# A change to a kernel

A Trainium2 kernel in raw Bass. Each change is traced through the code before it is run; then its result is given, and at the end why.

## The inputs

From the reference program:

~~~python
kernel_name = 'mk_gnn_preln_d1_gnn_r8_b86b4c'
_drawn_inputs = setup_inputs
def setup_inputs(seed: int=0):
    np.random.seed(seed)
    _w = jnp.asarray
    def _rec_inputs():
        import jax
        import jax.numpy as jnp
        _gk = jax.random.key(seed)
        x = -0.000202 + 1 * jax.random.normal(jax.random.fold_in(_gk, 1), (12500, 64), jnp.float32)
        src = jax.random.randint(jax.random.fold_in(_gk, 2), (400000,), 0, 12500, jnp.int32)
        dst = jax.random.randint(jax.random.fold_in(_gk, 3), (400000,), 0, 12500, jnp.int32)
        _o = jnp.argsort(dst, stable=True)
        src = src[_o]
        dst = dst[_o]
        return (x, src, dst)
    x, src, dst = _rec_inputs()
    def _L0_gnn_setup():
        import jax, jax.numpy as jnp
        import numpy as np
        N = 12500
        E = 150000
        D = 64
        L = 3
        key = jax.random.key(seed)
        ks = jax.random.split(key, 8)
        s = 1.0 / np.float32(np.sqrt(D))
        x = jax.random.normal(ks[0], (N, D), jnp.float32)
        edge_index = jax.random.randint(ks[1], (2, E), 0, N, dtype=jnp.int32)
        W1 = jax.random.normal(ks[2], (L, D, D), jnp.float32) * s
        b1 = jnp.zeros((L, D), jnp.float32)
        W2 = jax.random.normal(ks[3], (L, D, D), jnp.float32) * s
        b2 = jnp.zeros((L, D), jnp.float32)
        Wf = jax.random.normal(ks[4], (D, D), jnp.float32) * s
        bf = jnp.zeros((D,), jnp.float32)
        return {'x': x, 'edge_index': edge_index, 'W1': W1, 'b1': b1, 'W2': W2, 'b2': b2, 'Wf': Wf, 'bf': bf}
    _L0_gnn_all = _L0_gnn_setup()
    _L0_gnn_in = {k: v for k, v in _L0_gnn_all.items() if k in ('W1', 'b1', 'W2', 'b2', 'Wf', 'bf')}
    del _L0_gnn_all
    return {'x': x, 'src': src, 'dst': dst, 'L0_gnn_W1': _L0_gnn_in['W1'], 'L0_gnn_b1': _L0_gnn_in['b1'], 'L0_gnn_W2': _L0_gnn_in['W2'], 'L0_gnn_b2': _L0_gnn_in['b2'], 'L0_gnn_Wf': _L0_gnn_in['Wf'], 'L0_gnn_bf': _L0_gnn_in['bf']}
def setup_inputs(seed=0):
    import zlib
    import numpy as np
    out = dict(_drawn_inputs(seed))
    spreads = {'L0_gnn_b1': (0.0, 0.1), 'L0_gnn_b2': (0.0, 0.1), 'L0_gnn_bf': (0.0, 2.0)}
    factors = {'x': 119.276}
    for name, (base, spread) in spreads.items():
        noise = np.random.default_rng([zlib.crc32(name.encode()), seed]).standard_normal(out[name].shape)
        drawn = base * np.exp(spread * noise) if base else spread * noise
        out[name] = jnp.asarray(drawn.astype(out[name].dtype))
    for name, factor in factors.items():
        out[name] = (out[name] * factor).astype(out[name].dtype)
    return out
~~~

## The kernel

This version passes the check below. Parts that the changes do not touch are left out, as marked.

~~~python
from contextlib import ExitStack
import numpy as np
import concourse.bass as bass
from concourse import mybir
from concourse.alu_op_type import AluOpType as ALU
F32, F16, F8 = mybir.dt.float32, mybir.dt.float16, mybir.dt.float8e4
I32, U16, U8 = mybir.dt.int32, mybir.dt.uint16, mybir.dt.uint8
ACT = mybir.ActivationFunctionType
AX = mybir.AxisListType
ds = bass.ds
P = 128
N, D, L, E = 12500, 64, 3, 400000
# ... lines 13 to 33 left out
KG = 7
GROUPS = WT // KG
# ... lines 36 to 52 left out
PSLOTS = 2
LAG = 2
WR = 6
NB = 448
SBB = 4
SBC = NB * SBB
SBH = SBC // 2
# ... lines 60 to 67 left out
AHEAD = KG + 1
# ... lines 69 to 72 left out
FINISH = [(0, 4), (4, 3)]
# ... lines 74 to 84 left out
def gnn_kernel(nc, x, src, dst, W1, b1, W2, b2, Wf, bf, out):
    ctx = ExitStack()
    with ctx:
# ... lines 88 to 103 left out
        W1s = sb("W1s", [P, L, D], F32)
        W2s = sb("W2s", [D, L, D], F32)
        Wfs = sb("Wfs", [D, D], F32)
        W1b = sb("W1b", [P, L, P], F32)
# ... lines 108 to 128 left out
        counted_edges = sb("counted_edges", [P, 2, KG], F32)
# ... lines 130 to 143 left out
        def view(at, shape, dt, rows=P):
# ... lines 145 to 153 left out
        dst_t, at = view(0, [EC], I32, EP)
        src_t, at = view(at, [EC], I32, EP)
        pk, at = view(at, [FAN, 2 * GRAN], I32, EP)
        e1, at = view(at, [EC], I32, EP)
        e2, at = view(at, [EC], I32, EP)
        shift, at = view(at, [EP], F32, EP)
        firsts, at = view(at, [FAN], F32, EP)
        e4, at = view(at, [EC], I32, EP)
        halves_seen, at = view(at, [KT, 6], F32)
# ... lines 163 to 171 left out
        nodes = scrap.bitcast(F32)[0:EP, 0:KG * P]
        tops = firsts[:, 0:1]
        rises = scrap.bitcast(F32)[0:EP, KG * P + 2:KG * P + 2 + FAN + 1]
        sign_out = scrap[:, 2 * (KG * P + 4 + FAN + 1):][:, 0:2 * KG * FAN].rearrange("p (a k f) -> p a k f", a=2, k=KG)
        hot_r, at = view(0, [SLOTS, HW, P], F16)
        hot_c, at = view(at, [SLOTS, HW, CPITCH], F16)
        stage, at = view(at, [2, HBYTES // 2], U16)
        ctile, build_end = view(at, [2, HBYTES], U8)
        acc_high, at = view(build_end, [SB, 2, NB], F32)
        ring0, at = view(at, [RING0, CK * SBH], U8)
        spread, at = view(at, [WIDE, 2, CK * SBH], U8)
        win, at = view(at, [WR, 2 * WIN], I32)
# ... lines 184 to 190 left out
        zP, at = view(0, [SBC], F32)
        U, at = view(at, [SBH], F32)
        V, at = view(at, [SBH], F32)
        x_t, at = view(at, [SBT, D], F32)
        out_t, at = view(at, [SBT, D], F32)
        ring_last, at = view(at, [CK * SBH], U8)
# ... lines 197 to 202 left out
        tile_h, at = view(0, [D], F32)
        tile_agg, at = view(at, [D], F32)
        tile_x, at = view(at, [D], F32)
        tile_z, at = view(at, [D], F32)
        tile_hn, at = view(at, [D], F32)
        tile_m, at = view(at, [D], F32)
        zT_g, at = view(at, [P], F32, D)
        uT_g, at = view(at, [P], F32, D)
        hT_g, at = view(at, [P], F32, D)
        vT_g, at = view(at, [P], F32, D)
        e_dst, at = view(at, [1], I32)
        e_src, at = view(at, [1], I32)
        e_to, at = view(at, [1], I32)
        e_srcf, at = view(at, [1], F32)
        e_seen, at = view(at, [1], F32)
        e_msg, at = view(at, [D], F32)
        e_agg, at = view(at, [D], F32)
        e_diag, at = view(at, [P], F32)
        e_same, at = view(at, [P], F32)
        e_before, at = view(at, [P], F32)
        below, at = view(at, [P], F32)
        ps = ctx.enter_context(nc.psum_tensor("ps", [P, 8, 512], F32))
        s = {n: sem(n) for n in (
# ... lines 226 to 234 left out
            "low_unpacked", "counts_unpacked", "counts_used", "sums_kept", "sums_done", "sums_read", "u_done", "u_added", "u_kept", "own_done", "own_kept", "v_kept",
            "weights_turned", "weights_copied", "weights_multiplied", "weights_fused", "m_done", "m_kept", "x_again", "out_done", "out_made", "out_read", "out_stored",
# ... lines 237 to 252 left out
        def wait_alone(eng, semaphore, value):
            eng.wait_ge(semaphore, value)
            if not isinstance(value, int):
                eng.sem_inc(passed[{"SP": "sync", "Activation": "scalar", "PE": "tensor", "Pool": "gpsimd"}[eng.engine.name]], 1)
# ... lines 257 to 260 left out
        BOTH = (slice(0, 2 * EVENS), slice(2 * EVENS, KT))
# ... lines 262 to 279 left out
        def product(quarter):
            bank = 4 + 2 * (quarter % PSLOTS)
            return ps[:, bank:bank + 2, :].rearrange("p two n -> p (two n)").rearrange("p (c n) -> p c n", n=PITCH)
# ... lines 283 to 296 left out
        def fan(n):
            return ps[:, (n + 1) % 2 * 4:(n + 1) % 2 * 4 + 4, :].rearrange("p b n -> p (b n)").rearrange(
                "p (c n) -> p c n", n=256)[:, 0:KG, :]
        block = ctx.enter_context(nc.Block())
        @block.sync
        def _(sp):
            def edge_rows(a):
                return a.rearrange("(p c) -> p c", p=EP)
            for r in (slice(0, 112), slice(112, EP)):
                sp.dma_start(dst_t[r], edge_rows(dst)[r]).then_inc(s["dst_loaded"], 16)
            for r in (slice(0, 112), slice(112, EP)):
# ... lines 308 to 318 left out
            for half in range(2):
                sp.wait_ge(s["edges_packed"], half + 1)
                sp.wait_ge(s["columns_kept"], half + 1)
                words = slice(half * EC, (half + 1) * EC)
                for r in (slice(0, 112), slice(112, EP)):
# ... lines 324 to 342 left out
            def load_round(n):
                u, c = n // ROUND, n % ROUND
                if c == 0 and u % SB == 0:
                    for half in counts_stored:
                        sp.wait_ge(half, 64 * 2 * KG * (u // SB + 1))
# ... lines 348 to 385 left out
            def stretch_rows(a, st, piece, mine):
                lo, hi = X_PIECES[piece]
                place = st * KG + lo
# ... lines 389 to 395 left out
            def load_x(st):
                for piece in range(len(X_PIECES)):
                    frm, to = stretch_rows(x, st, piece, x_t)
                    sp.dma_start(to, frm).then_inc(s["x_again"], 16)
            def store_out(st):
                sp.wait_ge(s["out_made"], 2 * (st + 1))
                for piece in range(len(X_PIECES)):
                    to, frm = stretch_rows(out, st, piece, out_t)
                    sp.dma_start(to, frm).then_inc(s["out_stored"], 16)
# ... lines 405 to 445 left out
        def _(pool):
            nc.gpsimd.memset(msg[:, 2 * EVENS - 2:2 * EVENS, :], 0.0).then_inc(s["x_padded"], 1)
            nc.gpsimd.memset(ones[:], 1.0).then_inc(s["constants_made"], 1)
            for blocks in (W1b, W2b, Wfb):
                nc.gpsimd.memset(blocks[:], 0.0).then_inc(s["blocks_cleared"], 1)
            nc.gpsimd.iota(nodes, pattern=[[4 * P, KG], [2, P]], base=0, channel_multiplier=0,
# ... lines 452 to 473 left out
            for half in range(2):
                c = slice(half * FAN // 2, (half + 1) * FAN // 2)
                pool.wait_ge(s["columns_cut"], half + 1)
# ... lines 477 to 479 left out
            def gather(t):
                if t % KG == 0 or t < WR:
                    pool.wait_ge(s["starts_found"], t // KG + 1)
# ... lines 483 to 526 left out
        def _(dve):
# ... lines 528 to 533 left out
            def node_steps(n):
                places = range(n * KG, (n + 1) * KG)
# ... lines 536 to 547 left out
            for half in range(2):
                c, units = slice(half * EC // 2, (half + 1) * EC // 2), slice(half * FAN // 2, (half + 1) * FAN // 2)
# ... lines 550 to 558 left out
            def find_starts(n):
                t = slice(n * KG, (n + 1) * KG)
# ... lines 561 to 601 left out
            def make_hots(k):
                j, h, slot = k // HG, k % HG, k % SLOTS
                u, w = h // 2, slice(h % 2 * HW, (h % 2 + 1) * HW)
# ... lines 605 to 636 left out
            def judge_piece(n):
                if n == 0:
                    dve.wait_ge(s["batch_kept"], BUILD * QN)
                rows = row_edges[:, n * BUILD * QN // KG:(n + 1) * BUILD * QN // KG, :]
                v.tensor_reduce(counted_edges[:, 0, n:n + 1], rows, AX.XY, ALU.add)
                last = v.tensor_reduce(counted_edges[:, 1, n:n + 1], rows, AX.XY, ALU.max)
                if n == KG - 1:
                    link(last, dve)
            def judge():
                v.tensor_reduce(good[:, 0:1], counted_edges[:, 0, :], AX.X, ALU.add)
                link(v.tensor_reduce(good[:, 1:2], counted_edges[:, 1, :], AX.X, ALU.max), dve)
                link(v.tensor_scalar(good[:, 1:2], good[:, 1:2], NIBBLE - 1.0, None, ALU.is_le), dve)
            def find_peak(l, found, peaks):
                dve.wait_ge(s["peak_found"], found)
                v.tensor_reduce(scal[:, l, 0:1], peak[:, 0:peaks], AX.X, ALU.max).then_inc(s["peak_made"], 1)
            def make_scale(l):
                c = [scal[:, l, j:j + 1] for j in range(8)]
                if l:
                    dve.wait_ge(s["peak_shared"], l)
                else:
                    dve.wait_ge(s["peak_spread"], 1)
                    c[1] = ps[:, 2, P:P + 1]
                link(v.tensor_scalar(c[2], c[1], 2.0 ** -100, None, ALU.max), dve)
                link(v.tensor_scalar(c[3].bitcast(I32), c[2].bitcast(I32), 0x7F800000, None, ALU.bitwise_and), dve)
                link(v.reciprocal(c[4], c[3]), dve)
                link(v.tensor_scalar(c[6], c[3], 1.0 / SCALED / COUNT_UNIT, None, ALU.mult), dve)
                v.tensor_scalar(c[5], c[4], SCALED, None, ALU.mult).then_inc(s["scale_made"], 1)
            def lower_parts(l, n):
                t = slice(n * CK, (n + 1) * CK)
                dve.wait_ge(s["scale_made"], l + 1)
                dve.wait_ge(s["upper_made"], l * CH + n + 1)
                v.scalar_tensor_tensor(parts[:, t, D:P], msg[:, t, :], scal[:, l, 5:6], parts[:, t, 0:D], ALU.mult,
                                       ALU.subtract).then_inc(s["parts_made"], 1)
            def check_scale(l):
                dve.wait_ge(s["peak_found"], BLOCKS + l * 2 * SB)
                link(v.tensor_reduce(fits[:, l, 0:1], peak[:, EARLY_PEAKS[l]:2 * SB], AX.X, ALU.max), dve)
                link(v.tensor_scalar(fits[:, l, 1:2], fits[:, l, 0:1], scal[:, l, 5:6], SCALED_LIMIT, ALU.mult, ALU.is_le), dve)
            def unpack_tail(n):
                u, c = n // ROUND, n % ROUND
                dve.wait_ge(round_loaded[n % RING0], 16 * (n // RING0 + 1))
                if c == 0 and u > FUSED:
                    dve.wait_ge(s["counts_used"], u - FUSED)
                else:
                    dve.wait_ge(s["sums_done"], SBB * u)
                packed = ring0[:, n % RING0, :].bitcast(U16)
                v.tensor_scalar(spread[:, n % WIDE, 0, :].bitcast(U16), packed, 0x0F0F, None, ALU.bitwise_and)
                v.tensor_scalar(spread[:, n % WIDE, 1, :].bitcast(U16), packed, 4, 0x0F0F, ALU.logical_shift_right,
                                ALU.bitwise_and).then_inc(s["counts_unpacked"], 1)
            def unpack(sbase, l, c, after):
                g = sbase + (l - 1) * SB + after
                dve.wait_ge(counts_loaded[c % RING], (g * SLOT_LOADS[c % RING] + c // RING + 1) * 16)
                if c >= WIDE:
                    dve.wait_ge(s["counts_used"], used_before(g) + c - WIDE + 1)
                elif c == WIDE - 1:
                    dve.wait_ge(s["sums_done"], (UNITS + g) * SBB)
                else:
                    dve.wait_ge(s["counts_used"], used_before(g))
                packed = ring(c % RING).bitcast(U16)
                v.tensor_scalar(spread[:, c % WIDE, 0, :].bitcast(U16), packed, 0x0F0F, None, ALU.bitwise_and)
                v.tensor_scalar(spread[:, c % WIDE, 1, :].bitcast(U16), packed, 4, 0x0F0F, ALU.logical_shift_right,
                                ALU.bitwise_and).then_inc(s["counts_unpacked"], 1)
            def read_sums(l, i):
                g = i + l * SB
                for n, b in enumerate(BANKS):
                    dve.wait_ge(s["sums_done"], (UNITS - SB + g) * SBB + n + 1)
                    cols = slice(b * NB, (b + 1) * NB)
                    if l == 0:
                        if i == 0:
                            dve.wait_ge(s["sums_kept"], SBB * (UNITS - SB))
                        v.scalar_tensor_tensor(zP[:, cols], ps[:, b, 0:NB], scal[:, 0, 6:7], kept_sums(i, b), ALU.mult,
                                               ALU.add).then_inc(s["sums_read"], 1)
                    else:
                        v.tensor_scalar(zP[:, cols], ps[:, b, 0:NB], scal[:, l, 6:7], None, ALU.mult).then_inc(
                            s["sums_read"], 1)
            def add_own(l, i, b):
                g = i + l * SB
                if l:
                    dve.wait_ge(s["own_kept"], 2 * l * SB)
                else:
                    dve.wait_ge(s["hidden0_kept"], BLOCKS)
                dve.wait_ge(s["u_done"], g * 2 + b + 1)
                v.tensor_tensor(U[:, b * NB:(b + 1) * NB], ps[:, 4 + b, 0:NB], hT[:, ds(i * SBH + b * NB, NB)],
                                ALU.add).then_inc(s["u_added"], 1)
# ... lines 720 to 728 stand in the diff
                    dve.wait_ge(s["m_kept"], g * 2 + w + 1)
                    v.tensor_reduce(peak[:, ds(i * 2 + w, 1)], to, AX.XYZ, ALU.max,
                                    apply_absolute_value=True).then_inc(s["peak_found"], 1)
                else:
                    to, old = (a.rearrange("p (k w) d -> p k w d", w=2)[:, first:first + n, :, :] for a in (out_t, x_t))
                    if w == 0 and not (isinstance(i, int) and i == 0):
                        dve.wait_ge(s["out_stored"], 48 * i)
                    dve.wait_ge(s["x_again"], 48 * i + 48)
# ... lines 737 to 743 stand in the diff
                first = before[0] < l
                if l == 1 and first:
                    unpack(i, l, 1, 0)
                    finish(0, SB - 2, 0)
                    finish(0, SB - 2, 1)
                    lower_parts(1, 4)
                for c in range(1, CH):
                    if not (l == 1 and first and c == 1):
                        unpack(i, l, c, 0)
                    if c in (2, 3):
                        add_own(*before, c - 2)
                    if l == 1 and first and c + 4 < EARLY[1] + 2:
                        lower_parts(1, c + 4)
                    if l == L - 1 and first and c < 8:
                        judge_piece(c - 1)
                    if l == L - 1 and first and c == 10:
                        judge()
                    if c in (8, 9):
                        finish(*before, c - 8)
                        if last and c == 9 and l < L - 1:
                            find_peak(l + 1, BLOCKS + l * 2 * SB + EARLY_PEAKS[l + 1], EARLY_PEAKS[l + 1])
                        if first and c == 9:
                            lower_parts(l, CH - 2)
                            lower_parts(l, CH - 1)
                            check_scale(l)
                    if last and l < L - 1 and c >= 11:
                        if c == 11:
                            make_scale(l + 1)
                        for n in range(4 * (c - 11), min(4 * (c - 10), EARLY[l + 1] - 1)):
                            lower_parts(l + 1, n)
                if not (last and l == L - 1):
                    unpack(i, l, 0, 1)
                if last and l < L - 1:
                    lower_parts(l + 1, EARLY[l + 1] - 1)
            for k in range(BUILD * HG):
                j, h = k // HG, k % HG
                u = unit_of(j)
                make_hots(k)
                if k >= LAG:
                    turn_counts(k - LAG)
                if h == 0 and u >= 0:
                    unpack_low(ROUND * u + 1)
                if h == 1 and u >= 0:
                    unpack_high(ROUND * u)
                if h == 2 and u >= 0:
                    unpack_high(ROUND * u + 1)
                if h == 3 and 0 <= unit_of(j + 1) < FUSED:
                    unpack_low(ROUND * unit_of(j + 1))
                if k >= 3 and k % 2 == 1 and k // 2 - 1 < BLOCKS:
                    keep_message(k // 2 - 1)
                if k == SCALE_AT - 1:
                    find_peak(0, BLOCKS, BLOCKS)
                if k == SCALE_AT:
                    dve.wait_ge(s["peak_turned"], 1)
                    v.tensor_reduce(scal[0:1, 0, 7:8], ps[0:1, 2, 0:P], AX.X, ALU.max).then_inc(s["peak_row"], 1)
                if k == SCALE_AT + 1:
                    make_scale(0)
                for n in parts_at(k - 2):
                    lower_parts(0, n)
                if k == FUSE_AT + 2:
                    dve.wait_ge(s["weights_fused"], 1)
                    v.tensor_tensor(bf_last[:], bfrow[:], ps[:, 2, 3 * P + L:3 * P + L + D], ALU.add).then_inc(
                        s["weights_fused"], 1)
            for k in range(BUILD * HG - LAG, BUILD * HG):
                turn_counts(k)
            unpack_tail(ROUND * FUSED)
            unpack_tail(ROUND * FUSED + 1)
            unpack_tail(ROUND * FUSED + 2)
            for i in range(SB):
                n = ROUND * (UNITS - SB + i)
                if i:
                    read_sums(0, i - 1)
                    add_own(0, i - 1, 0)
                    add_own(0, i - 1, 1)
                unpack_tail(n + 1)
                if i >= 2:
                    finish(0, i - 2, 0)
                    finish(0, i - 2, 1)
                if i < SB - 1:
                    unpack_tail(n + 2)
# ... lines 824 to 885 left out
        def _(act):
            a = nc.scalar
            weights = [(W1s[0:D], W1.rearrange("l k m -> k l m")), (W1s[D:P], W1.rearrange("l k m -> k l m")),
                       (W2s[:], W2.rearrange("l k m -> k l m")), (Wfs[:], Wf),
                       (b2row[:], b2.rearrange("l d -> (l d)").partition_broadcast(P)), (bfrow[:], bf.partition_broadcast(P))]
            for r in (slice(0, D), slice(D, P)):
                weights += [(W1b[r, :, r], W1.rearrange("l k m -> k l m")), (W2b[r, :, r], W2.rearrange("l k m -> k l m")),
                            (Wfb[r, r], Wf), (b1s[r], b1.rearrange("l d -> d l")), (b2s[r], b2.rearrange("l d -> d l"))]
            assert len(weights) == WEIGHT_LOADS
            act.wait_ge(s["blocks_cleared"], 3)
            for to, frm in weights:
                if to.ndim == 3 and to.shape[0] == P and frm.ndim == 2:
                    to = to.rearrange("p l d -> p (l d)")
                with nc.allow_non_contiguous_dma(reason="192 biases"):
                    act.dma_start(to, frm).then_inc(s["weights_loaded"], 16)
            act.wait_ge(s["constants_made"], CONSTANTS)
            def count_fans(n):
                t = slice(n * KG, (n + 1) * KG)
# ... lines 904 to 906 left out
                for k in range(KG):
                    a.activation(sign_out[:, n % 2, k, :], fan(n)[:, k, 0:FAN], ACT.Sign, scale=-1.0,
                                 bias=node_less[:, n * KG + k:n * KG + k + 1], accum_out=signs[:, n * KG + k:n * KG + k + 1])
# ... lines 910 to 968 left out
            def keep_sums(u, b, bank):
# ... lines 970 to 972 left out
                a.activation(kept_sums(u % SB, b), ps[:, bank, 0:NB], ACT.Copy,
# ... lines 974 to 979 left out
            def keep_weights():
                act.wait_ge(s["weights_multiplied"], 1)
                for l in range(L - 1):
                    a.copy(W1b[:, l + 1, :], ps[:, 2, l * P:(l + 1) * P])
                    a.activation(b1_next[:, l:l + 1], ps[:, 2, 3 * P + l:3 * P + l + 1], ACT.Identity, bias=b1s[:, l + 1:l + 2])
                a.copy(Wfb[:], ps[:, 2, (L - 1) * P:L * P]).then_inc(s["weights_fused"], 1)
            def upper_parts(l, n):
                t = slice(n * CK, (n + 1) * CK)
                if l == 1:
# ... lines 989 to 992 left out
                    act.wait_ge(s["m_kept"], 2 * (n // ROUND + 1))
                if l == 2:
# ... lines 995 to 999 left out
                    if n >= EARLY[l]:
                        act.wait_ge(s["m_kept"], 2 * l * SB)
# ... lines 1002 to 1043 left out
            def epilogue(l, i):
                g = i + l * SB
                for b in range(2):
                    cols = slice(b * NB, (b + 1) * NB)
                    act.wait_ge(s["u_added"], g * 2 + b + 1)
                    a.activation(U[:, cols], U[:, cols], ACT.Relu).then_inc(s["u_kept"], 1)
                for b in range(2 if l < L - 1 else 0):
                    act.wait_ge(s["own_done"], g * 2 + b + 1)
                    a.activation(hT[:, ds(i * SBH + b * NB, NB)], ps[:, 4 + b, 0:NB], ACT.Identity,
                                 bias=b1_next[:, l:l + 1]).then_inc(s["own_kept"], 1)
                    a.activation(V[:, b * NB:(b + 1) * NB], ps[:, 4 + b, 0:NB], ACT.Relu,
                                 bias=b1_next[:, l:l + 1]).then_inc(s["v_kept"], 1)
# ... lines 1056 to 1091 left out
        def _(pe):
# ... lines 1093 to 1097 left out
            for n in range(GROUPS):
# ... lines 1099 to 1101 left out
                for k in range(KG):
                    c = (n * KG + k) * P
# ... lines 1104 to 1133 left out
                    if q >= PSLOTS:
                        pe.wait_ge(s["batch_kept"], q - PSLOTS + 1)
                    for c in range(QW):
                        w = q % 2 * QW + c
                        last = t.matmul(product(q)[:, c, 0:COLS], hot_r[:, slot, w, :], hot_c8[:, slot, w, 0:COLS], start=True,
                                        stop=True)
                    last.then_inc(s["batch_multiplied"], 1)
            def make_hidden(m):
                n = min(MB, HALF_T - m * MB) * P
                if m == 0:
                    pe.wait_ge(s["weights_loaded"], 16 * WEIGHT_LOADS)
                else:
                    pe.wait_ge(s["hidden0_kept"], m)
                pe.wait_ge(s["h0_kept"], m + 1)
                t.matmul(ps[:, 0, 0:n], W1b[:, 0, :], hT[:, m * MB * P:m * MB * P + n], start=True, stop=True).then_inc(
                    s["hidden0_done"], 1)
            def make_message(m):
                pe.wait_ge(s["hidden0_kept"], m + 1)
                if m:
                    pe.wait_ge(s["message_kept"], m)
                for c in range(min(MB, HALF_T - m * MB)):
                    last = t.matmul(ps[:, 2, c * P:(c + 1) * P], uS[:, c * P:(c + 1) * P], W2b[:, 0, :], start=True, stop=True)
                last.then_inc(s["message0_done"], 1)
            def add_kept(u, b, bank):
                t.matmul(ps[:, bank, 0:NB], ident[:], kept_sums(u % SB, b), start=True, stop=False)
            def multiply_chunk(u, c, b, bank, stop):
                for k in range(CK):
                    at = k * SBH + b % 2 * NB
                    last = t.matmul(ps[:, bank, 0:NB], parts[:, (ROUND * (u // SB) + c) * CK + k, :],
                                    spread[:, c, b // 2, at:at + NB].bitcast(F8), start=(u < SB or u >= UNITS - SB) and c == 0 and k == 0,
                                    stop=stop and k == CK - 1)
                return last
            def add_bank(u, b):
                if b == 0:
                    pe.wait_ge(s["parts_made"], ROUND * (u // SB + 1))
                if SBB * u + b >= 2:
                    pe.wait_ge(s["sums_kept"], SBB * u + b - 1)
                else:
                    pe.wait_ge(s["hidden0_kept"], BLOCKS)
                if u >= SB:
                    add_kept(u, b, b % 2)
                for c in range(ROUND):
                    pe.wait_ge(s["low_unpacked" if b < 2 else "counts_unpacked"], ROUND * u + c + 1)
                    last = multiply_chunk(u, c, b, b % 2, c == ROUND - 1)
                last.then_inc(s["sums_done"], 1)
            def turn_weights():
                pe.wait_ge(s["scale_made"], 1)
                for l in range(L):
                    last = t.transpose(ps[:, 2, l * P:(l + 1) * P], W2b[:, l, :], ident[:])
                last.then_inc(s["weights_turned"], 1)
            def multiply_weights():
                pe.wait_ge(s["weights_copied"], 1)
                for l in range(L):
                    later = W1b[:, l + 1, :] if l < L - 1 else Wfb[:]
                    t.matmul(ps[:, 2, l * P:(l + 1) * P], uS[:, l * P:(l + 1) * P], later, start=True, stop=True)
                    if l < L - 1:
                        t.matmul(ps[:, 2, 3 * P + l:3 * P + l + 1], later, b2s[:, l:l + 1], start=True, stop=True)
                t.matmul(ps[:, 2, 3 * P + L:3 * P + L + D], uS[0:D, 3 * P:4 * P], Wfs[:], start=True, stop=True).then_inc(
                    s["weights_multiplied"], 1)
            for k in range(BUILD * HG):
                j, h = k // HG, k % HG
                if k == FUSE_AT:
                    turn_weights()
                if k == FUSE_AT + 1:
                    multiply_weights()
                if k == SCALE_AT:
                    pe.wait_ge(s["peak_made"], 1)
                    t.matmul(ps[0:1, 2, 0:P], scal[:, 0, 0:1], ident[:], start=True, stop=True).then_inc(s["peak_turned"], 1)
                multiply_group(k)
                if k == SCALE_AT:
                    pe.wait_ge(s["peak_row"], 1)
                    t.matmul(ps[:, 2, P:P + 1], ones[0:1, :], scal[0:1, 0, 7:8], start=True, stop=True).then_inc(
                        s["peak_spread"], 1)
                if k % 2 == 0 and k // 2 < BLOCKS:
                    turn_h0(k // 2)
                if k % 2 == 1 and k // 2 < BLOCKS:
                    make_hidden(k // 2)
                if k % 2 == 0 and 1 <= k // 2 <= BLOCKS:
                    make_message(k // 2 - 1)
                if h == 1 and j < BUILD - 1:
# ... lines 1214 to 1219 stand in the diff
                steps = ["u0", "u1", "own", "", "m0", "m1"] if not final else ["u0", "u1", "", "", "m0", "m1"]
                if n >= len(steps) or not steps[n]:
                    return
                kind = steps[n][0]
                if kind == "u":
                    b = int(steps[n][1])
# ... lines 1226 to 1252 stand in the diff
                for c in range(CH):
                    wait_alone(pe, s["counts_unpacked"], chunks_before(g - SB) + c + 1)
                    if isinstance(i, int):
                        pe.wait_ge(s["parts_made"], l * CH + c + 1)
                    steps = [(k, b) for k in range(CK) for b in range(SBB)]
                    if c in (0, CH - 1):
                        steps.sort(key=lambda step: BANKS.index(step[1]))
                    for k, b in steps:
                        start, stop = c == 0 and k == 0, c == CH - 1 and k == CK - 1
                        if start:
                            wait_alone(pe, s["sums_read"], g * SBB + BANKS.index(b) + 1 - SBB)
                        at = k * SBH + b % 2 * NB
                        last = t.matmul(ps[:, b, 0:NB], parts[:, c * CK + k, :],
                                        spread[:, c % WIDE, b // 2, at:at + NB].bitcast(F8), start=start, stop=stop)
                        if stop:
                            last.then_inc(s["sums_done"], 1)
# ... lines 1269 to 1275 stand in the diff
                banks = range(SBB) if i < 0 else BANKS
                for c in range(ROUND):
                    pe.wait_ge(s["counts_unpacked"], ROUND * u + c + 1)
                    if c == 0 and u % SB == 0:
                        pe.wait_ge(s["parts_made"], ROUND * (u // SB + 1))
                    for n, b in enumerate(banks):
                        if c == 0:
                            if i < 0:
                                pe.wait_ge(s["sums_kept"], SBB * FUSED if b < 2 else SBB * (FUSED - 1))
                                add_kept(u, b, b)
                            elif i == 0:
                                pe.wait_ge(s["sums_kept"], SBB * FUSED + b + 1)
                            else:
                                pe.wait_ge(s["sums_read"], SBB * (i - 1) + n + 1)
                        last = multiply_chunk(u, c, b, b, c == ROUND - 1)
                        if c == ROUND - 1:
                            last.then_inc(s["sums_done"], 1)
                        elif n == SBB - 1:
                            last.then_inc(s["counts_used"], 1)
                        if i >= 1:
                            for later in MLP_AT.get(c * SBB + n + 1, ()):
                                mlp_stage(0, i - 1, later)
            for l in range(1, L):
                multiply_stretch(l, 0, (l - 1, SB - 1))
                with pe.Fori(1, SB) as i:
                    multiply_stretch(l, i, (l, i - 1))
            for n in range(8):
                mlp_stage(L - 1, SB - 1, n)
            def tile(l, i):
                act_before = tiles_before("scalar", l, i)
                wait_alone(pe, gs["vector"], tiles_before("vector", l, i) + 1)
                t.transpose(ps[0:D, 0, 0:P], tile_z, ident[:]).then_inc(gs["tensor"], 1)
                wait_alone(pe, gs["scalar"], act_before + 1)
                h = zT_g
                if l >= 0:
                    t.matmul(ps[0:D, 1, 0:P], W1s[0:D, l, :], zT_g, start=True, stop=True).then_inc(gs["tensor"], 1)
                    wait_alone(pe, gs["scalar"], act_before + 2)
                    t.matmul(ps[0:D, 2, 0:P], W2s[:, l, :], uT_g, start=True, stop=True).then_inc(gs["tensor"], 1)
                    if l < L - 1:
                        t.matmul(ps[:, 3, 0:D], uT_g, W2s[:, l, :], start=True, stop=True).then_inc(gs["tensor"], 1)
                    wait_alone(pe, gs["scalar"], act_before + 3)
                    h = hT_g
                if l < L - 1:
                    t.matmul(ps[0:D, 4, 0:P], W1s[0:D, l + 1, :], h, start=True, stop=True).then_inc(gs["tensor"], 1)
                    wait_alone(pe, gs["scalar"], act_before + TILE_SIGNALS["scalar"][l + 1])
                    t.matmul(ps[:, 5, 0:D], vT_g, W2s[:, l + 1, :], start=True, stop=True).then_inc(gs["tensor"], 1)
                else:
                    t.matmul(ps[:, 5, 0:D], h, Wfs[:], start=True, stop=True).then_inc(gs["tensor"], 1)
            def edges(l):
                with pe.Fori(0, EDGE_CHUNKS) as c:
                    wait_alone(pe, es[l]["vector"], c * 7 + 2)
                    t.matmul(ps[:, 6, 0:P], ones[:], e_diag, start=True, stop=True).then_inc(es[l]["tensor"], 1)
                    wait_alone(pe, es[l]["vector"], c * 7 + 3)
                    wait_alone(pe, es[l]["messages"], c * 16 + 16)
                    t.matmul(ps[:, 7, 0:D], e_same, e_msg, start=True, stop=True).then_inc(es[l]["tensor"], 1)
            general(pe, tile, edges)
_INS = ["x", "src", "dst", "L0_gnn_W1", "L0_gnn_b1", "L0_gnn_W2", "L0_gnn_b2", "L0_gnn_Wf", "L0_gnn_bf"]
def kernel(**inputs):
    import numpy as _np
    import concourse.bacc as _bacc
    from concourse import mybir as _mybir
    from concourse.bass_utils import run_bass_kernel_spmd as _run
    nc = _bacc.Bacc("TRN2", target_bir_lowering=False, num_devices=1)
    arrays, args = {}, []
    for name in _INS:
        a = _np.ascontiguousarray(inputs[name])
        arrays[f"in_{name}_dram"] = a
        args.append(nc.dram_tensor(f"in_{name}_dram", a.shape, _mybir.dt.from_np(a.dtype), kind="ExternalInput").ap())
    args.append(nc.dram_tensor("out_dram", (N, D), _mybir.dt.float32, kind="ExternalOutput").ap())
    gnn_kernel(nc, *args)
    r = _run(nc, [arrays], core_ids=[0])
    return r.results[0]["out_dram"]
~~~

## The check

Each version is built for the chip and then run in the instruction-level simulator with its race detector on. The run must end, and the outputs must be finite and agree with the reference within bounds. A version can fail by a data race, a semaphore race, a deadlock, NaN or inf, wrong values, a read of memory that it has not written, or a refusal by the build. The simulator fills memory that was never written with NaN and refuses most reads of bytes that still belong to an earlier tile.

## Change 1, to the kernel above

~~~diff
--- before.py
+++ after.py
@@ -720,9 +720,9 @@
             def finish(l, i, w):
                 g = i + l * SB
                 first, n = FINISH[w]
-                bank = ps[:, 6 + w, 0:n * P].rearrange("p (k w d) -> p k w d", w=2, d=D)
+                bank = ps[:, 6:8, first * D:(first + n) * D].rearrange("p w (k d) -> p k w d", d=D)
                 if l < L - 1:
-                    dve.wait_ge(s["m_done"], g * 2 + w + 1)
+                    dve.wait_ge(s["m_done"], g * 2 + 2)
                     to = halves[:, ds(i * 7 + first, n), :, :]
                     v.tensor_tensor(to, bank, b2row[:, l + 1:l + 2, :].unsqueeze(1).to_broadcast([P, n, 2, D]),
                                     ALU.add).then_inc(s["m_kept"], 1)
@@ -737,7 +737,7 @@
                     v.tensor_tensor(to, old, bf_last[:].unsqueeze(1).unsqueeze(1).to_broadcast([P, n, 2, D]),
                                     ALU.add).then_inc(s["m_kept"], 1)
                     dve.wait_ge(s["m_kept"], g * 2 + w + 1)
-                    dve.wait_ge(s["m_done"], g * 2 + w + 1)
+                    dve.wait_ge(s["m_done"], g * 2 + 2)
                     v.tensor_tensor(to, to, bank, ALU.add).then_inc(s["out_made"], 1)
             def stretch(l, i, before, last=False):
                 read_sums(*before)
@@ -1214,6 +1214,10 @@
                     turn_keys(j + 1)
                 if unit_of(j) >= 0:
                     add_bank(unit_of(j), h)
+            def swapped(l, b):
+                return b * l % 2
+            def half(n):
+                return slice(n * D, (n + 1) * D)
             def mlp_stage(l, i, n):
                 g = i + l * SB
                 final = l == L - 1
@@ -1226,27 +1230,31 @@
                     wait_alone(pe, s["sums_read"], g * SBB + 2 * b + 2)
                     for w in range(2):
                         cols = slice((2 * w + b) * NB, (2 * w + b + 1) * NB)
-                        last = t.matmul(ps[w * D:(w + 1) * D, 4 + b, 0:NB], W1s[:, l, :], zP[:, cols], start=True, stop=True)
+                        last = t.matmul(ps[half(w ^ swapped(l, b)), 4 + b, 0:NB], W1s[:, l, :], zP[:, cols], start=True, stop=True)
                     last.then_inc(s["u_done"], 1)
                 elif kind == "o":
+                    wait_alone(pe, s["u_kept"], g * 2 + 2)
                     for b in range(2):
-                        wait_alone(pe, s["u_kept"], g * 2 + b + 1)
-                        t.matmul(ps[:, 4 + b, 0:NB], W1b[:, l + 1, :], U[:, b * NB:(b + 1) * NB], start=True,
-                                 stop=True).then_inc(s["own_done"], 1)
+                        for r in range(2):
+                            last = t.matmul(ps[half(r ^ b), 4 + b, 0:NB], W1b[half(r), l + 1, half(r)],
+                                            U[half(r), b * NB:(b + 1) * NB], start=True, stop=True)
+                        last.then_inc(s["own_done"], 1)
                 else:
                     w = int(steps[n][1])
                     if final:
                         frm, weights = U, Wfb[:]
-                        pe.wait_ge(s["u_kept"], (g + 1) * 2)
+                        wait_alone(pe, s["u_kept"], (g + 1) * 2)
                     else:
                         frm, weights = V, W2b[:, l + 1, :]
-                        pe.wait_ge(s["v_kept"], (g + 1) * 2)
+                        wait_alone(pe, s["v_kept"], (g + 1) * 2)
                     if l == 0 and g:
-                        pe.wait_ge(s["m_kept"], 2 * (g - 1) + w + 1)
-                    first, tiles = FINISH[w]
-                    for k in range(tiles):
-                        c = (first + k) * P
-                        last = t.matmul(ps[:, 6 + w, k * P:(k + 1) * P], frm[:, c:c + P], weights, start=True, stop=True)
+                        pe.wait_ge(s["m_kept"], 2 * g)
+                    wait_alone(pe, s["m_done"], g * 2 + w)
+                    for c in range(KG * w, KG * (w + 1)):
+                        for r in range(2):
+                            tile_of = r ^ (0 if final else swapped(l + 1, c * D // NB))
+                            last = t.matmul(ps[half(c % 2), 6 + tile_of, half(c // 2)], frm[half(r), half(c)],
+                                            weights[half(r), half(r)], start=True, stop=True)
                     last.then_inc(s["m_done"], 1)
             def multiply_stretch(l, i, before):
                 g = i + l * SB
@@ -1269,7 +1277,7 @@
                     if c < CH - 1:
                         last.then_inc(s["counts_used"], 1)
                     mlp_stage(*before, c)
-            MLP_AT = {2: (0, 1), 4: (2,), 7: (4, 5)}
+            MLP_AT = {2: (0, 1), 4: (2,), 6: (4,), 7: (5,)}
             pe.wait_ge(s["weights_fused"], 2)
             for u in range(FUSED, UNITS):
                 i = u - (UNITS - SB)
~~~

### Trace

**1. Hunks in order.**
- `finish`: `bank` becomes `ps[:, 6:8, first * D:(first + n) * D]` viewed as `p k w d`; the `m_done` wait becomes `g * 2 + 2`, in both the `l < L - 1` arm and the final arm.
- New helpers: `swapped(l, b) = b * l % 2` and `half(n)`, a slice of 64.
- `mlp_stage` "u": the output half becomes `w ^ swapped(l, b)`, banks 4 and 5.
- "own": one `u_kept` wait for both b, then four 64x64 matmuls, with output half `r ^ b`.
- "m": waits become `wait_alone`, `m_kept` waits for `2 * g`, a new `m_done` wait appears, and 14 matmuls of 64x64 run per step into banks 6 and 7.
- `MLP_AT`: stage 4 moves to position 6, stage 5 stays at 7.

**2. Does the row swap stay consistent through the layers?**
`swapped` is 1 only for l = 1, b = 1.
- l = 0: "u" leaves node half w on rows w, and `hT` starts unswapped. "own" sends r to `half(r ^ b)`, so for b = 1 node half 0 lands on rows 64-127. `epilogue` copies `ps[:, 4 + b]` row for row into `hT` and V.
- l = 1: "u" for b = 1 writes `w ^ 1`, so `add_own` adds matching rows. "own" sends rows r to r ^ 1 for b = 1, which undoes the swap.
- l = 2: "u" has swap 0 and `hT` is unswapped.

The bias `b1_next` is per partition, and the loads of `b1s[r]` and the block weights treat both halves alike. Taking only `W1b[half(r), l + 1, half(r)]` loses nothing, because the blocks are cleared off the diagonal and their products stay block diagonal. The swap agrees at every layer.

**3. Does "m" place nodes where `finish` reads them?**
Column block c covers V columns 64c to 64c+63, and `c * D // NB` is c // 7, which is b. At l = 0, c = 0 gives r = 0 to bank 6 and r = 1 to bank 7. At c = 7, b = 1, so r = 0 goes to bank 7 and r = 1 to bank 6, undoing V's swap for layer 1. At l = 1, `swapped(2, ..)` is 0; in the final layer U is unswapped and `tile_of` is r.

The output is rows `half(c % 2)` and columns `half(c // 2)`: node 64c + j sits at tile c // 2, partition (c % 2) * 64 + j. That equals the old tile of 128 columns. `finish` with (0, 4) reads columns 0-255 of both banks and (4, 3) reads 256-447, as [P, n, 2, 64], matching `to`. The maximum column is 448, inside a 512-word bank. Values agree.

**4. Are all bytes written before `finish` reads?**
`finish` w = 0 covers c = 0 to 7, and c = 7 belongs to step m1, so the wait must cover both steps. `g * 2 + 2` does. The increment sits on the last matmul only; the Trainium skill's TensorE page says matmuls complete in program order, so the earlier thirteen have landed.

**5. Can PE overwrite banks 6 and 7 too early?**
m0 now writes both banks, so both finishes of g - 1 must be over.
- For l = 0, `m_kept >= 2 * g` says exactly this.
- For l >= 1 no such wait exists. The chain is `v_kept` (or `u_kept`), from ACT after `u_added`, from `add_own` at c = 2, 3 of the DVE stretch. Both finishes of the previous g stand at c = 8, 9 of the earlier stretch on the same queue. The DVE queue is strict FIFO, and the `m_kept`/`out_made` readers precede the adds.

For l = 1, i = 0 the previous finish is `finish(0, SB - 1)` in stretch (1, 0), again before. This closes.

**6. Deadlock with the wider waits?**
Tail of layer 0: the DVE start unpacks `ROUND * FUSED` through +2, and each trip but the last does n + 1 then n + 2, consistent with ROUND = 2, so positions run 1 to 8.
- Trip i = 2, PE: position 6 is c = 1, n = 1 and waits `m_kept >= 2` for g = 1. DVE trip 2 does `read_sums(0, 1)`, both `add_own`, `unpack_tail(n + 1)`, then `finish(0, 0, ·)`, which needs `m_done >= 2`, issued in PE trip 1. PE's c = 1 needs only that same unpack. No cycle.
- Last trip: `finish(0, SB - 2)` runs at the head of stretch (1, 0) and needs `m_done` from PE's last tail trip, already issued.
- "own" now waits for both `u_kept` first. Position 4 follows both "u" at position 2, and both `add_own` precede `unpack_tail(n + 1)`.
- In stretches, "own" sits after chunk 2; DVE's second `add_own` follows unpack 3, which needs at most `counts_used` 4 - WIDE, and PE has given 3. The old code also needed the second `u_kept` inside this stage.

**7. Is the new self-wait satisfiable?**
`wait_alone(pe, s["m_done"], g * 2 + w)`: at g = 0, w = 0 the value is 0; w = 1 waits for 1, given by m0. In a loop with register i, g * 2 is the total of the earlier stretches. PE is the only incrementer printed. The extra `passed` increments happen for register values only. Nothing printed depends on their count.

**8. Do different row tiles collide in PSUM?**
The PSUM page says two TensorE writes from different row tiles of one tiling mode into one bank x quadrant raise an error.
- "m" inside one step: r fixes the bank, so c and c + 1 with the same bank share a row tile. At l = 0, c = 6 to 7 the banks change owner: c = 5, r = 1 writes bank 7 rows 64-127 and c = 7, r = 0 does too. The `m_done` wait for `g * 2 + 1` stands exactly between them. Between g's, the wait for `g * 2` does the same.
- "own": b = 0 puts r = 0 on bank 4 rows 0-63 and r = 1 on bank 4 rows 64-127; b = 1 mirrors it in bank 5. These are different row tiles in one bank but disjoint quadrants. The page's measured error is for one bank x quadrant, though its vendor quotation forbids the whole bank. This remains a residual doubt.
- "own" after "u" in banks 4 and 5 is ordered by `u_kept`; "u" after "own" by the `v_kept` wait of "m".

**9. Operand legality.**
Stationary and moving both start at 64r, and outputs start at 0 or 64; the tiling in 64x64 is listed. Every matmul has `start=True, stop=True`, so clearing bits harms no open group. `bank` has three free dims (k step 64, w step 512, d) and is the only PSUM input. The advanced page allows one instruction to read several banks. V and U overwrites follow `own_done` and `u_done` of the next g, after the "m" matmuls on PE.

**10. Weighing.**
No fault was found on the printed lines. The riskiest new access is step m1 at l = 0 writing bank 7 from row tile 0 after row tile 1 wrote it, closed by `wait_alone(pe, s["m_done"], g * 2 + w)`. The doubt left is "own", with two row tiles in one bank on disjoint quadrants, which could show as a bank conflict if the checker counts whole banks. The forecast is a pass.

Verdict before the run: it passes the check (chance of passing: 80 in 100).

### Result

The version passed the check. It also gave the right result on a Trainium2 chip.

## Why change 1 passed

A near version failed with a data race:

~~~text
PsumBankConflict: PSUM bank conflict (core 0): PE WRITE(ps) and the earlier PE WRITE(ps) both use PSUM bank 7, partitions 64-95, and nothing orders them: the earlier instruction is PE instruction #9208 and engine PE is only synchronized with PE instructions through #9175. PSUM collision: two Tensor Engine matmuls from different row tiles (stationary operands at SBUF partitions 64 and 0, tiling mode 64x64) write the same PSUM bank quadrant (partitions 64-127 and 64-127) without ordering. The PE array runs different row tiles of one tiling mode concurrently; on trn2 this is NRT error 1004 (PSUM_COLLISION) at 4 or more fp32 columns per matmul and silently wrong sums at 1-2 columns.
[cut]
~~~

From that version to this one:

~~~diff
--- before.py
+++ after.py
@@ -1250,6 +1250,6 @@
                     if l == 0 and g:
                         pe.wait_ge(s["m_kept"], 2 * g)
-                    first, tiles = FINISH[w]
-                    for c in range(2 * first, 2 * (first + tiles)):
+                    wait_alone(pe, s["m_done"], g * 2 + w)
+                    for c in range(KG * w, KG * (w + 1)):
                         for r in range(2):
                             tile_of = r ^ (0 if final else swapped(l + 1, c * D // NB))
@@ -1278,5 +1278,5 @@
                         last.then_inc(s["counts_used"], 1)
                     mlp_stage(*before, c)
-            MLP_AT = {2: (0, 1), 4: (2,), 7: (4, 5)}
+            MLP_AT = {2: (0, 1), 4: (2,), 6: (4,), 7: (5,)}
             pe.wait_ge(s["weights_fused"], 2)
             for u in range(FUSED, UNITS):
~~~

The easiest place to break is the layer-0 "m" step, where banks 6 and 7 change row tile. `tile_of = r ^ (0 if final else swapped(l + 1, c * D // NB))` gives bank 7 to r = 1 for c = 0 to 6 and to r = 0 for c = 7 to 13. The stationary operand `frm[half(r), half(c)]` starts at partition 0 or 64, so r is the row tile. Thus c = 5, r = 1 and c = 7, r = 0 both write bank 7, partitions 64-127.

The near version's first step ran c = 0 to 7 (`FINISH[0]` is `(0, 4)`), so that change fell inside one loop with no wait. The message names bank 7, stationary starts 64 and 0, and partitions 64-127 twice; c = 5 against c = 7 is likely its pair.

Here `range(KG * w, KG * (w + 1))` splits at c = 7, and `wait_alone(pe, s["m_done"], g * 2 + w)` makes the second step wait for the first step's last matmul.

The rule, from the message and the PSUM page: two row tiles of one tiling mode must not write one bank and quadrant unordered. Program order does not serve, since row tiles run concurrently. The old kernel used 128-row operands here, hence one row tile.

The trace in hindsight. The forecast was right. Step 8 decided it: it named c = 5, r = 1 against c = 7, r = 0 in bank 7 and closed the pair with the `m_done` wait. Recounted, the 14 matmuls per step, the owner change at c = 7 and the waits 2g and 2g + 1 all hold. Step 8's doubt about "own", two row tiles in one bank on disjoint quadrants, is settled for this checker by the pass; the chip run gave the right result too, though the page's AWS quotation speaks of the whole bank. Step 6 inferred ROUND = 2 and bounded by WIDE, whose value is left out.

To carry over. When matmuls are split into 64-row operands, list for each PSUM bank and quadrant which row tile writes it, in issue order; at every change of row tile within one tiling mode look for a wait on the earlier matmul's completion or an explicit drain, because program order on the Tensor Engine is not enough.
